# Residual plus masked, condition-weighted linear layer with bias over batched sequences

A Trainium2 kernel in raw Bass, and a series of changes to it. Each change is traced through the code, then its result is given.

Every engine walks one Python list, `tasks`, and executes the kinds of entry meant for it, so each engine's queue follows the same order while semaphores tie the engines together. The `first`, `rest` and `store` tasks split each half of the weights into three bf16 parts on the scalar, vector and gpsimd engines and write them to `scratch` in DRAM. The sync engine reloads those parts with `load_chunks` into ring slots, a `dup` task copies one 32-row quadrant, and `s1` multiplies the slot by the block-diagonal `ydiag`, after which the vector engine applies the mask into `wbot`. The `s2` tasks multiply `wbot` by `xs`, the vector engine adds bias and residual, and the scalar engine stores the output. Until unit 1 needs it, `wbot[1]` serves as staging for the early ring slots and for the early halves' `raw` and `parts` buffers.

## The reference

~~~python
import numpy as np
import jax
import jax.numpy as jnp
def _softmax(x, axis=-1):
    return jax.nn.softmax(x, axis=axis)
def _gelu(x):
    return jax.nn.gelu(x, approximate=True)
def _silu(x):
    return jax.nn.silu(x)
def _sigmoid(x):
    return jax.nn.sigmoid(x)
def _layernorm(x, axis=-1, eps=1e-05):
    m = jnp.mean(x, axis=axis, keepdims=True)
    v = jnp.var(x, axis=axis, keepdims=True)
    return (x - m) / jnp.sqrt(v + eps)
def _scatter_add(tgt, idx, src, axis=0):
    return tgt.at[idx].add(src)
def _segment_sum(src, seg, n):
    return jax.ops.segment_sum(src, seg, n)
kernel_name = 'mk_cond_resid_d1_seqx_r2_b8e4bc'
def setup_inputs(seed: int=0):
    np.random.seed(seed)
    _w = jnp.asarray
    def _rec_inputs():
        import jax
        import jax.numpy as jnp
        _rk = jax.random.key(seed)
        x = 7.22e-05 + 1 * jax.random.normal(jax.random.fold_in(_rk, 1), (128, 128, 512), jnp.float32)
        _lenS = 128 - jax.random.randint(jax.random.fold_in(_rk, 7), (128,), 0, max(1, 128 // 4) + 1, jnp.int32)
        _lenS2 = 128 - jax.random.randint(jax.random.fold_in(_rk, 8), (128,), 0, max(1, 128 // 4) + 1, jnp.int32)
        cond_8 = jax.random.uniform(jax.random.fold_in(_rk, 11), (128, 8), jnp.float32, 0.0, 0.999837)
        return (x, cond_8)
    x, cond_8 = _rec_inputs()
    def _L0_cond_setup():
        import jax, jax.numpy as jnp
        import numpy as np
        key = jax.random.key(seed)
        k1, k2, k3, k4, k5 = jax.random.split(key, 5)
        B, N, T, O, G = (32, 128, 512, 512, 8)
        x = jax.random.normal(k1, (B, N, T), dtype=jnp.float32)
        y = jax.random.uniform(k2, (B, G), dtype=jnp.float32)
        weight = jax.random.normal(k3, (G, O, T), dtype=jnp.float32) * (1.0 / np.sqrt(T))
        mask = jax.random.uniform(k4, (O, T), dtype=jnp.float32)
        bias = jax.random.normal(k5, (O,), dtype=jnp.float32)
        return {'x': x, 'y': y, 'weight': weight, 'mask': mask, 'bias': bias}
    _L0_cond_all = _L0_cond_setup()
    _L0_cond_in = {k: v for k, v in _L0_cond_all.items() if k in ('weight', 'mask', 'bias')}
    del _L0_cond_all
    return {'x': x, 'cond_8': cond_8, 'L0_cond_weight': _L0_cond_in['weight'], 'L0_cond_mask': _L0_cond_in['mask'], 'L0_cond_bias': _L0_cond_in['bias']}
def reference(x, cond_8, L0_cond_weight, L0_cond_mask, L0_cond_bias):
    import jax
    import jax.numpy as jnp
    def _L0_cond_ref(x, y, weight, mask, bias):
        import jax, jax.numpy as jnp
        import numpy as np
        masked_w = weight * mask[None, :, :]
        w_bot = jnp.einsum('bg,got->bot', y, masked_w)
        return jnp.einsum('bnt,bot->bno', x, w_bot) + bias
    x = x + _L0_cond_ref(x, cond_8, L0_cond_weight, L0_cond_mask, L0_cond_bias)
    return x
_drawn_inputs = setup_inputs
def setup_inputs(seed=0):
    import zlib
    import numpy as np
    out = dict(_drawn_inputs(seed))
    spreads = {}
    factors = {}
    for name, (base, spread) in spreads.items():
        noise = np.random.default_rng([zlib.crc32(name.encode()), seed]).standard_normal(out[name].shape)
        drawn = base * np.exp(spread * noise) if base else spread * noise
        out[name] = jnp.asarray(drawn.astype(out[name].dtype))
    for name, factor in factors.items():
        out[name] = (out[name] * factor).astype(out[name].dtype)
    return out
~~~

## The kernel

This version passes the check below.

~~~python
import concourse.bass as bass
from concourse import mybir
from contextlib import ExitStack
NB, NN, NT, NO, NG = 128, 128, 512, 512, 8
P = 128
BB = 32
BATCHES = NB // BB
SLICE = 128
SLICES = NO // SLICE
KT = NT // P
OJ = 2
OG = 8
CO = OG * OJ
CS = SLICE // CO
ROWS = NG * OJ
QUAD = 2 * ROWS
PAIRED = ((0, 2), (2, 0))
PROD = 6
KROWS = PROD * ROWS
BANK = 512
CW = OG * P
LC = 2
RING = (8, 4)
GB = BANK // NN
GROUPS = BB // GB
UNITS = BATCHES * SLICES
CHUNKS = KT * CS
LOADS = CHUNKS // LC
BURST = CHUNKS // GROUPS
PIECES = SLICES * KT
HW = CW // 2
HALVES = 2 * PIECES
EARLY = 15
RAW = (5, 3)
PARTS = (6, 2)
MK = 2
XPRE = 4
Y_AT = 3
START = 7
EACH = 2
S1B = 4
S2B = 4
Y_STEPS = 5 + 3 * OJ
X_AT = [2 + 17 * g // 10 for g in range(GROUPS)]
def cond_resid_kernel(nc: bass.Bass, x, w, mask, y, bias, pick, out, scratch):
    fp32 = mybir.dt.float32
    bf16 = mybir.dt.bfloat16
    ALU = mybir.AluOpType
    ACT = mybir.ActivationFunctionType
    assert HW == BANK and BB * OJ * OG == BANK and BURST == S1B
    tasks = []
    emitted = {"first": 0, "rest": 0, "store": 0}
    def advance(kind, n):
        n = min(n, HALVES)
        tasks.extend((kind, h) for h in range(emitted[kind], n))
        emitted[kind] = max(emitted[kind], n)
    def duplicate(c):
        tasks.extend(("dup", m) for m in range(c // LC, min(c + BURST, UNITS * CHUNKS) // LC))
    def stage1(c):
        tasks.extend(("s1", c + i) for i in range(BURST))
    def prepare(n):
        for _ in range(n):
            h = emitted["first"]
            advance("store", h - 1)
            advance("rest", h)
            advance("first", h + 1)
    prepare(Y_AT)
    tasks.append(("y", 0))
    prepare(START - Y_AT)
    duplicate(0)
    for c in range(0, CHUNKS, BURST):
        stage1(c)
        duplicate(c + BURST)
        if c % CS + BURST == CS:
            prepare(EACH)
    alone = emitted["rest"]
    for g in range(UNITS * GROUPS):
        c = (g + GROUPS) * BURST
        h = emitted["first"]
        if c < UNITS * CHUNKS:
            stage1(c)
        advance("rest", h)
        advance("first", h + 1)
        duplicate(c + BURST)
        advance("store", h)
        advance("rest", h + 1)
        tasks.append(("s2", g))
    ctx = ExitStack()
    with ctx:
        def sb(name, shape, dt):
            return ctx.enter_context(nc.sbuf_tensor(name, shape, dt))
        def sem(name):
            return ctx.enter_context(nc.semaphore(name))
        WB = KT * BB * SLICE
        wbot = [sb(f"wbot{i}", [P, WB], fp32) for i in range(2)]
        xs = sb("xs", [P, BB, KT, NN], fp32)
        wring = sb("wring", [KROWS, RING[1], LC * CW], bf16)
        ydiag = sb("ydiag", [KROWS, NB, OJ], bf16)
        mask_sb = sb("mask_sb", [P, KT, SLICE], fp32)
        bias_sb = sb("bias_sb", [P, SLICES], fp32)
        def wtile(u):
            return wbot[u % 2][:, :].rearrange("p (k b o) -> p k b o", k=KT, b=BB)
        def staged(g):
            u, gg = divmod(g, GROUPS)
            return wtile(u)[:, KT - 1, gg * GB:(gg + 1) * GB, :]
        words = LC * CW // 2
        assert RING[0] * words <= WB // 2
        ring = ([wbot[1][0:KROWS, i * words:(i + 1) * words].bitcast(bf16) for i in range(RING[0])],
                [wring[:, i, :] for i in range(RING[1])])
        def load_slot(m):
            late = m >= LOADS
            at, n = m - (LOADS if late else 0), RING[late]
            return ring[late][at % n], at % n + (RING[0] if late else 0), at // n + 1, m - n if at >= n else None
        room = [WB // 2]
        def early(words):
            room[0] += words
            assert room[0] <= WB
            return wbot[1][:, room[0] - words:room[0]]
        raw = ([early(HW) for _ in range(RAW[0])],
               [sb(f"raw{i}", [P, HW], fp32)[:, :] for i in range(RAW[1])])
        parts = ([early(3 * HW // 2).bitcast(bf16).rearrange("p (j c) -> p j c", j=3) for _ in range(PARTS[0])],
                 [sb(f"parts{i}", [P, 3, HW], bf16)[:, :, :] for i in range(PARTS[1])])
        def slot(ring, h):
            late = h >= EARLY
            h0 = EARLY if late else 0
            n = len(ring[late])
            return ring[late][(h - h0) % n], h - n if h - n >= h0 else None
        y_rep = wbot[0][0:KROWS, 0:NB]
        y_rest = wbot[0][0:KROWS, NB:2 * NB]
        y_sum = wbot[0][0:KROWS, 2 * NB:4 * NB].rearrange("p (o b) -> p o b", o=OJ)
        pick_sb = wbot[0][0:KROWS, 7 * NB:7 * NB + 3 * OJ]
        y_bf = [wbot[0][0:KROWS, (4 + i) * NB:(4 + i) * NB + NB // 2].bitcast(bf16) for i in range(3)]
        ps1 = [ctx.enter_context(nc.psum_tensor(f"ps1_{i}", [P, BANK], fp32)) for i in range(S1B)]
        ps2 = [ctx.enter_context(nc.psum_tensor(f"ps2_{i}", [P, BANK], fp32)) for i in range(S2B)]
        s_const = sem("s_const")
        s_raw = [sem(f"s_raw{i}") for i in range(RAW[0] + RAW[1])]
        s_mask = [sem(f"s_mask{i}") for i in range(KT // MK)]
        s_w1 = sem("s_w1")
        s_rest = sem("s_rest")
        s_restp = sem("s_restp")
        s_w2 = sem("s_w2")
        s_w3 = sem("s_w3")
        s_scr = [sem(f"s_scr{i}") for i in range(HALVES)]
        s_y = sem("s_y")
        s_wring = [sem(f"s_wring{i}") for i in range(sum(RING))]
        s_pair = [sem(f"s_pair{i}") for i in range(sum(RING))]
        s_dup = [sem(f"s_dup{i}") for i in range(2)]
        s_s1 = sem("s_s1")
        s_ev = sem("s_ev")
        s_x = [sem(f"s_x{i}") for i in range(GROUPS)]
        s_s2 = sem("s_s2")
        s_o = sem("s_o")
        s_out = [sem(f"s_out{i}") for i in range(2)]
        block = ctx.enter_context(nc.Block())
        def scratch_written(eng, h):
            eng.wait_ge(s_scr[h], 16)
        def raw_loaded(eng, h):
            late = h >= EARLY
            h0 = EARLY if late else 0
            i, turn = (h - h0) % RAW[late], (h - h0) // RAW[late]
            eng.wait_ge(s_raw[i + (RAW[0] if late else 0)], 16 * (turn + 1))
        def load_raw(eng, h):
            dst, before = slot(raw, h)
            if before is not None:
                eng.wait_ge(s_w3, before + 1)
            late = h >= EARLY
            i = (h - (EARLY if late else 0)) % RAW[late] + (RAW[0] if late else 0)
            eng.dma_start(dst, w[h // 2, :, h % 2 * HW:(h % 2 + 1) * HW]).then_inc(s_raw[i], 16)
        def duplicate_quadrant(eng, m, copy):
            at, i, turn, _ = load_slot(m)
            eng.wait_ge(s_wring[i], 16 * turn)
            copy(at[2 * QUAD:KROWS, :], at[0:QUAD, :]).then_inc(s_dup[m % 2], 1)
        def subtract_w1(eng, h, done):
            src = slot(raw, h)[0]
            raw_loaded(eng, h)
            eng.wait_ge(s_w1, h + 1)
            eng.tensor_tensor(src, src, slot(parts, h)[0][:, 0, :], ALU.subtract).then_inc(done, 1)
        def rest_made(eng, h):
            if h < alone:
                eng.wait_ge(s_rest, h + 1)
            else:
                eng.wait_ge(s_restp, h - alone + 1)
        @block.sync
        def _(eng):
            def load_mask(u, i):
                if u:
                    eng.wait_ge(s_ev, (u - 1) * CHUNKS + (i + 1) * MK * CS)
                eng.dma_start(mask_sb[:, i * MK:(i + 1) * MK, :], mask[u % SLICES, :, i * MK:(i + 1) * MK, :])\
                   .then_inc(s_mask[i], 16)
            def load_chunks(m):
                u, c = divmod(m * LC, CHUNKS)
                k, c = divmod(c, CS)
                piece = (u % SLICES) * KT + k
                if u < SLICES:
                    scratch_written(eng, 2 * piece)
                    scratch_written(eng, 2 * piece + 1)
                to, i, _, before = load_slot(m)
                if before is not None:
                    eng.wait_ge(s_s1, (before + 1) * LC)
                at, row = scratch[piece, 0, c:c + LC, :], CS * CW
                w1_w2 = bass.AP(tensor=at.tensor, offset=at.offset, ap=[[row, QUAD], [1, LC * CW]])
                w1_w3 = bass.AP(tensor=at.tensor, offset=at.offset,
                                ap=[[row, ROWS], [2 * ROWS * row, 2], [1, LC * CW]])
                eng.dma_start(to[0:QUAD, :], w1_w2).then_inc(s_wring[i], 16)
                eng.dma_start(to[QUAD:2 * QUAD, :], w1_w3).then_inc(s_pair[i], 16)
            def load_x(batch, g):
                if batch:
                    eng.wait_ge(s_o, (SLICES * batch - 1) * GROUPS + g + 1)
                eng.dma_start(xs[:, g * GB:(g + 1) * GB, :, :], x[batch, :, g * GB:(g + 1) * GB, :, :])\
                   .then_inc(s_x[g], 16)
            loaded = 0
            for loaded in range(RAW[0]):
                load_raw(eng, loaded)
                if loaded == 1:
                    load_x(0, 0)
            loaded += 1
            for at, rows, repeats in ((0, ROWS, OJ), (ROWS, ROWS, OJ), (QUAD, QUAD, 2 * OJ),
                                      (2 * QUAD, ROWS, OJ), (2 * QUAD + ROWS, ROWS, OJ)):
                eng.dma_start(y_rep[at:at + rows, :],
                              bass.AP(tensor=y.tensor, offset=y.offset,
                                      ap=[[NB, NG], [0, repeats], [1, NB]])).then_inc(s_const, 16)
            eng.dma_start(pick_sb, pick).then_inc(s_const, 16)
            load_mask(0, 0)
            load_mask(0, 1)
            eng.dma_start(bias_sb[:, :], bias).then_inc(s_const, 16)
            issued = 0
            for g in range(1, XPRE):
                load_x(0, g)
            for kind, i in tasks:
                if kind == "store":
                    while loaded < HALVES and (slot(raw, loaded)[1] is None or slot(raw, loaded)[1] <= i):
                        load_raw(eng, loaded)
                        loaded += 1
                if kind == "s1":
                    while issued < UNITS * LOADS and i >= LC * (issued + 1 - RING[issued >= LOADS]):
                        load_chunks(issued)
                        issued += 1
                    if i >= MK * CS and i % (MK * CS) == BURST:
                        load_mask(*divmod(i // (MK * CS) - 1 + KT // MK, KT // MK))
                if kind == "s2":
                    if i < GROUPS - XPRE:
                        load_x(0, i + XPRE)
                    for batch in range(1, BATCHES):
                        at = i - (batch * SLICES - 1) * GROUPS
                        if at in X_AT:
                            load_x(batch, X_AT.index(at))
        @block.gpsimd
        def _(eng):
            for kind, h in tasks:
                if kind == "rest":
                    src, to = slot(raw, h)[0], slot(parts, h)[0]
                    if h >= alone:
                        subtract_w1(eng, h, s_restp)
                    rest_made(eng, h)
                    eng.wait_ge(s_w2, h + 1)
                    eng.tensor_tensor(to[:, 2, :], src, to[:, 1, :], ALU.subtract).then_inc(s_w3, 1)
        @block.scalar
        def _(eng):
            def store_out(g):
                u, gg = divmod(g, GROUPS)
                eng.wait_ge(s_o, g + 1)
                eng.dma_start(out[u, :, gg * GB:(gg + 1) * GB, :], staged(g)).then_inc(s_out[u % 2], 16)
            for kind, i in tasks:
                if kind == "first":
                    to, before = slot(parts, i)
                    if before is not None:
                        scratch_written(eng, before)
                    raw_loaded(eng, i)
                    eng.activation(to[:, 0, :], slot(raw, i)[0], ACT.Copy).then_inc(s_w1, 1)
                if kind == "rest":
                    rest_made(eng, i)
                    eng.activation(slot(parts, i)[0][:, 1, :], slot(raw, i)[0], ACT.Copy).then_inc(s_w2, 1)
                if kind == "store":
                    eng.wait_ge(s_w3, i + 1)
                    eng.dma_start(scratch[i // 2].rearrange("j p c -> p j c")[:, :, i % 2 * HW:(i % 2 + 1) * HW],
                                  slot(parts, i)[0]).then_inc(s_scr[i], 16)
                if kind == "dup" and i % 2 == 1:
                    duplicate_quadrant(eng, i, lambda to, src: eng.activation(to, src, ACT.Copy))
                if kind == "s2" and i:
                    store_out(i - 1)
            store_out(UNITS * GROUPS - 1)
            for i in range(2):
                eng.wait_ge(s_out[i], 16 * GROUPS * (UNITS // 2))
            for h in range(HALVES):
                scratch_written(eng, h)
        @block.vector
        def _(eng):
            steps = [0]
            def step(ins):
                steps[0] += 1
                ins.then_inc(s_y, 1)
                eng.wait_ge(s_y, steps[0])
            def block_diagonal_y():
                eng.wait_ge(s_const, 16 * 7)
                step(eng.tensor_copy(y_bf[0], y_rep))
                step(eng.tensor_tensor(y_rest, y_rep, y_bf[0], ALU.subtract))
                step(eng.tensor_copy(y_bf[1], y_rest))
                step(eng.tensor_tensor(y_rest, y_rest, y_bf[1], ALU.subtract))
                step(eng.tensor_copy(y_bf[2], y_rest))
                for o in range(OJ):
                    step(eng.tensor_scalar(y_sum[:, o, :], y_bf[0], pick_sb[:, o:o + 1], None, ALU.mult))
                    step(eng.scalar_tensor_tensor(out=y_sum[:, o, :], in0=y_bf[1],
                                                  scalar=pick_sb[:, OJ + o:OJ + o + 1],
                                                  in1=y_sum[:, o, :], op0=ALU.mult, op1=ALU.add))
                    step(eng.scalar_tensor_tensor(out=ydiag[:, :, o], in0=y_bf[2],
                                                  scalar=pick_sb[:, 2 * OJ + o:2 * OJ + o + 1],
                                                  in1=y_sum[:, o, :], op0=ALU.mult, op1=ALU.add))
                assert steps[0] == Y_STEPS
            for kind, i in tasks:
                if kind == "y":
                    block_diagonal_y()
                if kind == "rest" and i < alone:
                    subtract_w1(eng, i, s_rest)
                if kind == "dup" and i % 2 == 0:
                    duplicate_quadrant(eng, i, eng.tensor_copy)
                if kind == "s1":
                    u, c = divmod(i, CHUNKS)
                    k, c = divmod(c, CS)
                    eng.wait_ge(s_s1, i + 1)
                    eng.wait_ge(s_mask[k // MK], 16 * (u + 1))
                    if u >= 2 and k == KT - 1 and c == 0:
                        eng.wait_ge(s_out[u % 2], 16 * GROUPS * (u // 2))
                    if u >= 2 and k == 0 and c == 0:
                        eng.wait_ge(s_s2, GROUPS * (u - 1))
                    if u == 1 and k == KT // 2 and c == 0:
                        for h in range(EARLY):
                            scratch_written(eng, h)
                    outs = slice(c * CO, (c + 1) * CO)
                    m = mask_sb[:, k, outs].rearrange("p (g o) -> p g o", o=OJ)
                    eng.tensor_tensor(
                        wtile(u)[:, k, :, outs].rearrange("p b (g o) -> p g b o", o=OJ),
                        ps1[i % S1B][:, :].rearrange("p (g b o) -> p g b o", g=OG, o=OJ),
                        m.unsqueeze(2).to_broadcast([P, OG, BB, OJ]), ALU.mult).then_inc(s_ev, 1)
                if kind == "s2":
                    u, gg = divmod(i, GROUPS)
                    sl = u % SLICES
                    eng.wait_ge(s_s2, i + 1)
                    eng.scalar_tensor_tensor(
                        out=staged(i), in0=ps2[i % S2B][:, :].rearrange("p (b n) -> p b n", b=GB),
                        scalar=bias_sb[:, sl:sl + 1], in1=xs[:, gg * GB:(gg + 1) * GB, sl, :],
                        op0=ALU.add, op1=ALU.add).then_inc(s_o, 1)
        @block.tensor
        def _(eng):
            for kind, i in tasks:
                if kind == "s1":
                    m, batch = i // LC, i // CHUNKS // SLICES
                    if i == 0:
                        eng.wait_ge(s_y, Y_STEPS)
                    at, j, turn, _ = load_slot(m)
                    if i % LC == 0:
                        eng.wait_ge(s_wring[j], 16 * turn)
                        eng.wait_ge(s_pair[j], 16 * turn)
                        eng.wait_ge(s_dup[m % 2], m // 2 + 1)
                    if i >= S1B:
                        eng.wait_ge(s_ev, i - S1B + 1)
                    for og in range(OG):
                        cols, row = BB * OJ, (i % LC) * CW + og * P
                        ins = eng.matmul(ps1[i % S1B][:, og * cols:(og + 1) * cols],
                                         at[:, row:row + P],
                                         ydiag[:, batch * BB:(batch + 1) * BB, :]
                                         .rearrange("p b o -> p (b o)"), start=True, stop=True)
                    ins.then_inc(s_s1, 1)
                if kind == "s2":
                    u, gg = divmod(i, GROUPS)
                    if gg == 0:
                        eng.wait_ge(s_ev, (u + 1) * CHUNKS)
                    eng.wait_ge(s_x[gg], 16 * (u // SLICES + 1))
                    if i >= S2B:
                        eng.wait_ge(s_o, i - S2B + 1)
                    for b in range(GB):
                        for k in range(KT):
                            ins = eng.matmul(ps2[i % S2B][:, b * NN:(b + 1) * NN],
                                             wtile(u)[:, k, gg * GB + b, :], xs[:, gg * GB + b, k, :],
                                             start=(k == 0), stop=(k == KT - 1))
                    ins.then_inc(s_s2, 1)
def kernel(x, cond_8, L0_cond_weight, L0_cond_mask, L0_cond_bias):
    import numpy as np
    import concourse.bacc as bacc
    from concourse.bass_utils import run_bass_kernel_spmd
    fp32 = mybir.dt.float32
    nc = bacc.Bacc("TRN2", target_bir_lowering=False, num_devices=1, dynamic_dma_scratch_size=64)
    a = {
        "x": np.asarray(x).reshape(BATCHES, BB, NN, KT, P).transpose(0, 4, 1, 3, 2),
        "w": np.asarray(L0_cond_weight).reshape(NG, SLICES, CS, OG, OJ, KT, P)
        .transpose(1, 5, 0, 4, 2, 3, 6).reshape(PIECES, P, CW),
        "mask": np.asarray(L0_cond_mask).reshape(SLICES, SLICE, KT, P).transpose(0, 3, 2, 1),
        "y": np.asarray(cond_8).T,
        "bias": np.asarray(L0_cond_bias).reshape(SLICES, SLICE).T,
    }
    pick = np.zeros((KROWS, 3, OJ), np.float32)
    for r in range(QUAD):
        pick[r, 0, r % OJ] = 1
        pick[QUAD + r, PAIRED[r % 2][1], r // 2 % OJ] = 1
        pick[2 * QUAD + r, 1, r % OJ] = 1
    a["pick"] = pick.reshape(KROWS, 3 * OJ)
    arrays, aps = {}, {}
    for name, v in a.items():
        arrays[f"in_{name}"] = v = np.ascontiguousarray(v)
        aps[name] = nc.dram_tensor(f"in_{name}", v.shape, mybir.dt.from_np(v.dtype), kind="ExternalInput").ap()
    out = nc.dram_tensor("out", (UNITS, SLICE, BB, NN), fp32, kind="ExternalOutput").ap()
    scratch = nc.dram_tensor("w_parts", (PIECES, 3, P, CW), mybir.dt.bfloat16, kind="Internal").ap()
    cond_resid_kernel(nc, aps["x"], aps["w"], aps["mask"], aps["y"], aps["bias"], aps["pick"],
                      out, scratch)
    r = run_bass_kernel_spmd(nc, [arrays], core_ids=[0])
    got = r.results[0]["out"].reshape(BATCHES, SLICES, SLICE, BB, NN)
    return np.ascontiguousarray(got.transpose(0, 3, 4, 1, 2)).reshape(NB, NN, NO)
~~~

## The check

Each version is built for the chip and then run in the instruction-level simulator with its race detector on. The run must end, and the outputs must be finite and agree with the reference within bounds. A version can fail by a data race (a PSUM bank conflict among them), a semaphore race, a deadlock, NaN or inf, wrong values, a read of memory that it has not written, or a refusal by the build. The simulator fills memory that was never written with NaN and refuses most reads of bytes that still belong to an earlier tile.

## Change 1, to the kernel above

~~~diff
--- before.py
+++ after.py
@@ -35,9 +35,12 @@
 PARTS = (6, 2)
 MK = 2
 XPRE = 4
-Y_AT = 3
-START = 7
-EACH = 2
+Y_AT = 6
+LAG = 2
+START = 8
+EACH = (1,1,1,1,1,1,1,0)
+X_EARLY = (2, 3, 4, 5)
+AHEAD = 1
 S1B = 4
 S2B = 4
 Y_STEPS = 5 + 3 * OJ
@@ -61,18 +64,19 @@
     def prepare(n):
         for _ in range(n):
             h = emitted["first"]
-            advance("store", h - 1)
+            advance("store", h - LAG)
             advance("rest", h)
             advance("first", h + 1)
     prepare(Y_AT)
     tasks.append(("y", 0))
     prepare(START - Y_AT)
-    duplicate(0)
+    for c in range(0, AHEAD * BURST, BURST):
+        duplicate(c)
     for c in range(0, CHUNKS, BURST):
         stage1(c)
-        duplicate(c + BURST)
-        if c % CS + BURST == CS:
-            prepare(EACH)
+        if c + AHEAD * BURST <= CHUNKS:
+            duplicate(c + AHEAD * BURST)
+        prepare(EACH[c // BURST])
     alone = emitted["rest"]
     for g in range(UNITS * GROUPS):
         c = (g + GROUPS) * BURST
@@ -211,8 +215,6 @@
             loaded = 0
             for loaded in range(RAW[0]):
                 load_raw(eng, loaded)
-                if loaded == 1:
-                    load_x(0, 0)
             loaded += 1
             for at, rows, repeats in ((0, ROWS, OJ), (ROWS, ROWS, OJ), (QUAD, QUAD, 2 * OJ),
                                       (2 * QUAD, ROWS, OJ), (2 * QUAD + ROWS, ROWS, OJ)):
@@ -224,8 +226,6 @@
             load_mask(0, 1)
             eng.dma_start(bias_sb[:, :], bias).then_inc(s_const, 16)
             issued = 0
-            for g in range(1, XPRE):
-                load_x(0, g)
             for kind, i in tasks:
                 if kind == "store":
                     while loaded < HALVES and (slot(raw, loaded)[1] is None or slot(raw, loaded)[1] <= i):
@@ -235,6 +235,9 @@
                     while issued < UNITS * LOADS and i >= LC * (issued + 1 - RING[issued >= LOADS]):
                         load_chunks(issued)
                         issued += 1
+                    for g in range(XPRE):
+                        if i == X_EARLY[g] * BURST:
+                            load_x(0, g)
                     if i >= MK * CS and i % (MK * CS) == BURST:
                         load_mask(*divmod(i // (MK * CS) - 1 + KT // MK, KT // MK))
                 if kind == "s2":
~~~

The change reschedules the prologue: `block_diagonal_y` comes later, `store` trails `first` by `LAG`, halves are prepared per burst, and the first four `load_x` calls move among the `s1` tasks. Two things are to be checked: whether each `s_scr` that `load_chunks` awaits is raised by a store queued ahead of any `dup` needing that load, and whether each reused `parts` slot is stored before its next `first`.

With `LAG = 2`, preparing half h queues stores through h - 3, then `rest` h - 1, then `first` h. `START = 8` puts stores 0 to 4 ahead of `dup` 0, and seven bursts add one each: store 5 follows `dup` 3, 6 follows `dup` 5, 7 follows `dup` 7, 8 follows `dup` 9, 9 follows `dup` 11, and so on to 11 after `dup` 15. In the first four units load m awaits half 2 * (m // 4) and the next one. So `dup` 4 needs 2 and 3, `dup` 8 needs 4 and 5, `dup` 12 needs 6 and 7, `dup` 16 needs 8 and 9, all queued earlier. In steady iteration g the `dup` tasks need nothing above half 10 + g, and stores through 11 + g (or through 31, the last) at least precede them.

The prologue starts 8 + 7 = 15 halves, exactly `EARLY`. Their `parts` ring has six slots, so `first` h awaits half h - 6, within h - 3. Halves 15 and 16 find fresh late slots. From 17 on, `first` h awaits h - 2, whose store the previous steady iteration queued. The moved `load_x` calls have batch 0 and carry no wait.

Verdict: it passes the check.

Result: the version passed the check.

## Change 2, to the kernel above

~~~diff
--- before.py
+++ after.py
@@ -30,7 +30,7 @@
 PIECES = SLICES * KT
 HW = CW // 2
 HALVES = 2 * PIECES
-EARLY = 15
+EARLY = 14
 RAW = (5, 3)
 PARTS = (6, 2)
 MK = 2
~~~

The change lowers `EARLY` from 15 to 14, so half 14 takes its `raw` and `parts` slots from the dedicated late buffers instead of from `wbot[1]`. Two things are to be checked: whether `load_raw` and `raw_loaded` agree on the `s_raw` semaphore and turn of every half from 14 on, and whether the vector engine's `s_scr` wait covers every half staged in `wbot[1]` before unit 1 overwrites it.

`load_raw` picks `(h - EARLY) % 3 + 5` for a late half, and `raw_loaded` waits on the same index with turn `(h - EARLY) // 3`. Both read `EARLY`, so halves 14, 15 and 16 use `s_raw` 5, 6 and 7 at 16, half 17 uses `s_raw` 5 at 32, and the 18 late halves make six turns on each. `load_raw(17)` first waits for `s_w3` to reach 15, so half 14 has finished with its buffer. The late `parts` ring agrees too: 14 and 15 find fresh slots, and `first` 16 awaits `s_scr[14]`, whose store the first steady iteration queues before the second iteration queues `first` 16.

`slot` sends only halves 0 to 13 to `wbot[1]`. Their buffers occupy its second half, which unit 1 first writes at `k == KT // 2`, chunk 48. There the vector engine waits over `range(EARLY)`, the same 14 halves. The prologue queues stores 0 to 12 and the first steady iteration queues 13, four iterations ahead of chunk 48's own `s1` entry, so the wait is met. Half 14 lies in dedicated buffers and needs no wait there.

Verdict: it passes the check.

Result: the version passed the check.

## Change 3, on top of change 1

~~~diff
--- before.py
+++ after.py
@@ -38,8 +38,8 @@
 Y_AT = 6
 LAG = 2
 START = 8
-EACH = (1,1,1,1,1,1,1,0)
-X_EARLY = (2, 3, 4, 5)
+EACH = (1, 1, 1, 1, 1, 1, 1, 0)
+X_EARLY = (1, 3, 5, 7)
 AHEAD = 1
 S1B = 4
 S2B = 4
~~~

The change sets `X_EARLY` to (1, 3, 5, 7), so the sync engine issues the first four `load_x` calls at chunks 4, 12, 20 and 28, and it respaces the `EACH` tuple. Two things are to be checked: whether every `s_x[g]` awaited by an `s2` task is raised by a load that sync can reach beforehand, and whether the `load_chunks` calls around those loads still reach sync before their `dup` tasks need them.

`X_EARLY[g] * BURST` is 4, 12, 20 and 28, and each value matches exactly one `s1` entry of the prologue, whose chunks run from 0 to 31. Sync thus issues `load_x(0, 0)` to `load_x(0, 3)` once each, before the first `s2` entry, which follows chunks 32 to 35. Each adds 16 to its own `s_x[g]`, the count that `16 * (u // SLICES + 1)` asks for in batch 0. Groups 4 to 7 are still issued at `s2` entries 0 to 3, four entries ahead of use, and what sync awaits there needs no later `s2`.

In an `s1` entry the `while` loop over `load_chunks` stands before the `X_EARLY` test. Loads 0 to 7 go at chunk 0, loads 8 to 15 at chunk 2 * (m - 7), loads 16 and 17 at chunks 26 and 28. The `dup` for load m comes after chunk 4 * (m // 2) - 1: `dup` 8 after chunk 15, `dup` 16 after chunk 31. With batch 0, `if batch:` is false, so `load_x` waits on nothing and cannot hold back a later load. Loads 0 and 1 need only stores 0 and 1, which stand ahead of `dup` 0; every later load still precedes its `dup`.

Verdict: it passes the check.

Result: the version passed the check.

## Change 4, on top of change 3

~~~diff
--- before.py
+++ after.py
@@ -39,7 +39,7 @@
 LAG = 2
 START = 8
 EACH = (1, 1, 1, 1, 1, 1, 1, 0)
-X_EARLY = (1, 3, 5, 7)
+X_EARLY = (4, 5, 6, 7)
 AHEAD = 1
 S1B = 4
 S2B = 4
~~~

The change sets `X_EARLY` to (4, 5, 6, 7), so the sync engine issues the first four `load_x` calls at chunks 16, 20, 24 and 28. Two things are to be checked: whether each of these four groups of `xs` is loaded exactly once and guarded by `s_x[g]` before `s2` reads it, and whether no wait ahead of these loads in the sync queue depends on an `s2` task.

The four positions become chunks 16, 20, 24 and 28, each the number of one `s1` entry, so groups 0 to 3 are loaded once for batch 0. Groups 4 to 7 come from the separate test `i < GROUPS - XPRE`. `load_x` adds 16 to `s_x[g]`, and the tensor engine waits for 16 on `s_x[gg]` before it reads that group. The vector engine reads the same group of `xs` only after `s_s2` reaches i + 1, hence after those matmuls. No group is read unloaded or written twice for this batch.

Ahead of chunk 28's load, sync waits on four kinds of semaphore. `load_chunks` has gone as far as load 17, with `s_scr` 0 to 9 and at most 16 on `s_s1`. `load_raw` has gone as far as half 17, with at most 10 on `s_w3`. `load_mask(1, 0)` wants 16 on `s_ev`. Stores 0 to 9, rests 0 to 9 and chunks 0 to 15 all stand in the prologue, and unit 0's `s1` tasks wait on no `s2` semaphore. The first `s2` entry follows chunk 35, so no circle can form.

Verdict: it passes the check.

Result: the version passed the check.

## Change 5, to the kernel above

~~~diff
--- before.py
+++ after.py
@@ -36,7 +36,7 @@
 MK = 2
 XPRE = 4
 Y_AT = 3
-START = 7
+START = 6
 EACH = 2
 S1B = 4
 S2B = 4
~~~

The change lowers `START` from 7 to 6, so one half fewer is prepared before the first `stage1`, and half 14 is first handled in the steady loop. Two things are to be checked: whether the stores queued before each `dup` cover the `s_scr` waits of the `load_chunks` calls it needs, and whether half 14 has left its early slots before unit 1 writes that part of `wbot[1]`.

With `START = 6` the prologue queues stores 0 to 3 before `dup` 0. At chunk 0 sync issues loads 0 to 7, which await `s_scr` 0 to 3, so all of them can run and `dup` 4 and 5 get their data. `prepare(EACH)` after chunks 7, 15, 23 and 31 then queues stores 4 and 5, 6 and 7, 8 and 9, 10 and 11. `dup` 8 needs 4 and 5, `dup` 12 needs 6 and 7, `dup` 16 needs 8 and 9, and each pair stands one `prepare` ahead. The `dup` tasks of steady iteration g need halves no higher than 10 + g, with stores through 11 queued before iteration 0 and through 12 + g, at most 31, before each later one.

Six plus eight halves start in the prologue, so `first` 14 falls in steady iteration 0 and store 14 in iteration 1. `alone` becomes 13, and both the vector filter and `rest_made` use that value, so gpsimd subtracts halves 13 and 14 under `s_restp`. Unit 1 writes the staging part of `wbot[1]` from chunk 48, in iteration 4, after waiting on `s_scr` 0 to 14. By the Trainium skill's page on DMA, a full 16 means the data has landed, so half 14's slots are free.

Verdict: it passes the check.

Result: the version passed the check.

## Change 6, on top of change 2

~~~diff
--- before.py
+++ after.py
@@ -30,13 +30,13 @@
 PIECES = SLICES * KT
 HW = CW // 2
 HALVES = 2 * PIECES
-EARLY = 14
+EARLY = 13
 RAW = (5, 3)
 PARTS = (6, 2)
 MK = 2
 XPRE = 4
 Y_AT = 3
-START = 7
+START = 5
 EACH = 2
 S1B = 4
 S2B = 4
~~~

The change lowers `START` to 5 and `EARLY` to 13, so fewer halves are prepared before the first `stage1`, and half 13 moves to the late buffers. Two things are to be checked: whether the scalar queue stores halves 2 and 3 ahead of any `dup` whose `load_chunks` awaits their `s_scr`, and whether the `s_scr` wait over `range(EARLY)` covers every half staged in `wbot[1]`.

Preparing half h queues stores through h - 2. With `START = 5`, the scalar queue therefore holds stores 0, 1 and 2 before `dup` 1. Store 3 comes from the first `prepare(EACH)`, which follows `dup` 5. At the `s1` entry for chunk 0, `RING[0]` is 8, so sync issues loads 0 to 7 in order. Loads 0 to 3 read piece 0 and await `s_scr` 0 and 1. Load 4 reads piece 1 and calls `scratch_written` for halves 2 and 3.

Sync stops at load 4, because `s_scr[3]` is raised only by store 3. The scalar engine passes `dup` 1 and 3, then reaches `dup` 5, which wants 16 on `s_wring[5]`. Load 5 would raise it, but it stands behind load 4 in sync's queue, and store 3 stands behind `dup` 5 in the scalar queue. Each waits for the other. The vector engine likewise waits in `dup` 4 for `s_wring[4]`.

The second place holds: `slot` puts only halves 0 to 12 in `wbot[1]`, and `range(EARLY)` waits for those 13. Execution never reaches that wait.

Verdict: it deadlocks.

Result: the version deadlocked.

~~~text
DeadlockException: Deadlock detected!
simulate(): machine quiescent with 7 timeline(s) still parked — deadlock:
  Core 0: SP waits for ACT, ACT waits for SP.
  Core 0: SP is stuck at I-94 (DMACopy, kernel.py:204): s_scr3 (Sem119) is 0 and must be >= 16. ACT I-1310 (DMACopy, kernel.py:275) would add 16, but comes 1 instruction after I-1308, where ACT is stuck.
  Core 0: ACT is stuck at I-1308 (Activation, kernel.py:278): s_wring5 (Sem154) is 0 and must be >= 16. SP I-98 (DMACopy, kernel.py:204) would add 16, but comes 3 instructions after I-94, where SP is stuck; 1 more instruction would add to it.
  Core 0: PE is stuck at I-4276 (EventSemaphore, just before kernel.py:358): s_wring4 (Sem153) is 0 and must be >= 16. SP I-94 (DMACopy, kernel.py:204) would add 16, but SP is stuck at it; 1 more instruction would add to it.
[cut]
~~~

## Change 7, on top of change 5

~~~diff
--- before.py
+++ after.py
@@ -30,13 +30,13 @@
 PIECES = SLICES * KT
 HW = CW // 2
 HALVES = 2 * PIECES
-EARLY = 15
+EARLY = 12
 RAW = (5, 3)
 PARTS = (6, 2)
 MK = 2
 XPRE = 4
 Y_AT = 3
-START = 6
+START = 4
 EACH = 2
 S1B = 4
 S2B = 4
~~~

The change lowers `START` to 4 and `EARLY` to 12, so four halves are begun before the first `stage1`, and halves from 12 on use the late buffers. Two things are to be checked: whether every late `parts` slot is stored before the `first` that reuses it, and whether each `s_scr` that `load_chunks` awaits comes from a store ahead, in the scalar queue, of the `dup` needing that load.

`START = 4` and four calls of `prepare(EACH)` start 4 + 8 = 12 halves, 0 to 11, all early. Steady iteration 0 starts half 12, and halves 12 and 13 find the two late `parts` slots fresh. `first` 14 awaits half 12, whose store iteration 1 queues; `first` 14 belongs to iteration 2. In general the store of h - 2 stands one iteration ahead of `first` h, so this place holds.

Preparing half h queues stores through h - 2, so only stores 0 and 1 precede `dup` 1 in the scalar queue. Store 2 is in the `prepare(EACH)` after chunks 4 to 7, directly behind `dup` 5. At chunk 0 sync issues loads 0 to 7 in order. Loads 0 to 3 need `s_scr` 0 and 1 and go out. Load 4 belongs to piece 1 and first awaits `s_scr[2]`, which is still 0.

The scalar engine completes `dup` 1 and 3 and then waits in `dup` 5 for 16 on `s_wring[5]`. Load 5 supplies that, behind load 4. Load 4 needs store 2, behind `dup` 5. The circle is closed, and neither queue advances.

Verdict: it deadlocks.

Result: the version deadlocked.

~~~text
DeadlockException: Deadlock detected!
simulate(): machine quiescent with 7 timeline(s) still parked — deadlock:
  Core 0: SP waits for ACT, ACT waits for SP.
  Core 0: SP is stuck at I-91 (EventSemaphore, just before kernel.py:204): s_scr2 (Sem118) is 0 and must be >= 16. ACT I-1307 (DMACopy, kernel.py:275) would add 16, but comes 1 instruction after I-1305, where ACT is stuck.
  Core 0: ACT is stuck at I-1305 (Activation, kernel.py:278): s_wring5 (Sem154) is 0 and must be >= 16. SP I-96 (DMACopy, kernel.py:204) would add 16, but comes 4 instructions after I-91, where SP is stuck; 1 more instruction would add to it.
[cut]
~~~
